# A change to a kernel

A Trainium2 kernel in raw Bass. Each change is traced through the code before it is run; then its result is given, and at the end why.

## The inputs

From the reference program:

~~~python
kernel_name = 'mk_xattn_ffn_d1_seqx_r2_3bedf5'
~~~

The reference program's inputs, by name, type and shape:

~~~text
x: float32 [4, 2048, 512]
ctx_1024: float32 [4, 154, 512]
L0_xattn_Wq: float32 [512, 1024]
L0_xattn_Wkv: float32 [512, 2048]
L0_xattn_Wout: float32 [1024, 512]
L0_xattn_bout: float32 [512]
L0_ffn_w1: float32 [2048, 512]
L0_ffn_b1: float32 [2048]
L0_ffn_w2: float32 [512, 2048]
L0_ffn_b2: float32 [512]
L0_ffn_gamma: float32 [512]
L0_ffn_beta: float32 [512]
~~~

## The kernel

This version passes the check below.

~~~python
import concourse.bass as bass
from concourse import mybir
from contextlib import ExitStack
FP32 = mybir.dt.float32
BF16 = mybir.dt.bfloat16
I16 = mybir.dt.int16
ALU = mybir.AluOpType
ACT = mybir.ActivationFunctionType
AX = mybir.AxisListType
P = 128
B, S, D = 4, 2048, 512
HID = 2048
KV = 154
INNER = 1024
T = B * S // P
KD, KH, KI = D // P, HID // P, INNER // P
HALF = HID // 2
BODY = 8
TURNS = T // BODY
TAIL = KV - P
NB = B * (TAIL + 1)
WELEMS = HID * D
EPS = 1e-5
QMAX = 127.0
OFFSET = 2 ** 14
ROUND = 1.5 * 2 ** 23
MAGIC = ROUND + OFFSET
def block_program(nc, x, ctxT, wvT, wout, bout, w1T, b1, w2T, b2, gamma, beta, out, tail_rows):
    es = ExitStack()
    with es:
        def sb(name, shape, dt=FP32):
            return es.enter_context(nc.sbuf_tensor(name, shape, dt))
        def ps(name, shape, dt=FP32):
            return es.enter_context(nc.psum_tensor(name, shape, dt))
        def sem(name):
            return es.enter_context(nc.semaphore(name))
        w1q = sb("w1q", [P, KD, HID], BF16)
        w2q = sb("w2q", [P, KH, D], BF16)
        gamma_b = sb("gamma_b", [P, D])
        beta_b = sb("beta_b", [P, D])
        b2_b = sb("b2_b", [P, D])
        bout_b = sb("bout_b", [P, D])
        b1_b = sb("b1_b", [P, HID])
        attn = sb("attn", [P, 4 * B, D])
        ident = sb("ident", [P, P], BF16)
        x1 = sb("x1", [P, 8, D])
        xb = sb("xb", [P, 8, D])
        hx = sb("hx", [P, 4, D])
        xqT = sb("xqT", [P, 2, KD, P], BF16)
        hid = sb("hid", [P, 2, HID])
        hround = sb("hround", [P, 2, HID])
        hqT = sb("hqT", [P, 2, KH, P], BF16)
        y = sb("y", [P, 4, D])
        stat6 = sb("stat6", [P, 8, 6])
        mv = sb("mv", [P, 8, 2])
        var_e = sb("var_e", [P, 8])
        rstd = sb("rstd", [P, 8])
        xmax = sb("xmax", [P, 8])
        xstep = sb("xstep", [P, 8])
        xscale = sb("xscale", [P, 8])
        xdeq = sb("xdeq", [P, 8])
        hmax = sb("hmax", [P, 8])
        hstep = sb("hstep", [P, 8])
        hscale = sb("hscale", [P, 8])
        hdeq = sb("hdeq", [P, 8])
        neg_half = sb("neg_half", [P, 1])
        flat = xb[:, 2:8, :].rearrange("p r n -> p (r n)")
        ctx = flat[:, 0:KD * B * KV].rearrange("p (k n) -> p k n", k=KD)
        ctx_tail = flat[:, KD * B * KV:KD * (B * KV + NB)]\
            .rearrange("p (k n) -> p k n", k=KD)
        raw = sb("raw", [P, 2 * KI, D])
        wv_raw, wout_raw = raw[:, 0:KI, :], raw[:, KI:2 * KI, :]
        w2_raw = raw[:, :, :].rearrange("p k n -> p (k n)")
        w1_raw = [hid, hround]
        wvo = hqT[:, :, :, :].rearrange("p a k n -> p (a k n)").bitcast(FP32)\
            .rearrange("p (k n) -> p k n", k=KD)
        tail_out = y[0:NB, 0, :]
        pick_mean = y[0:NB, 1, 0:P]
        wpart = sb("wpart", [P, 2, 16])
        wsum = sb("wsum", [P, 2])
        wmean = sb("wmean", [P, 2])
        wscale = sb("wscale", [P, 2])
        ones = sb("ones", [P, P])
        p_ffn1 = ps("p_ffn1", [P, HID])
        p_hT = ps("p_hT", [P, KH, P], BF16)
        p_xT = ps("p_xT", [P, KD, 2 * P], BF16)
        p_y = ps("p_y", [P, D])
        p_mean = p_xT[:, :, :].rearrange("p k n -> p (k n)").bitcast(FP32)
        p_wsum = p_hT[:, :, :].rearrange("p k n -> p (k n)").bitcast(FP32)
        ins_loaded = [sem(f"ins_loaded{i}") for i in range(KI)]
        ctx_loaded = sem("ctx_loaded")
        w1_loaded = [sem(f"w1_loaded{k}") for k in range(2)]
        w2_loaded = [sem(f"w2_loaded{k}") for k in range(4)]
        vec_loaded = sem("vec_loaded")
        b1_loaded = sem("b1_loaded")
        ones_set, ident_set = sem("ones_set"), sem("ident_set")
        wvo_done, wvo_copied = sem("wvo_done"), sem("wvo_copied")
        ctx_means, tail_gathered = sem("ctx_means"), sem("tail_gathered")
        attn_done, attn_copied = sem("attn_done"), sem("attn_copied")
        mean_done, mean_copied = sem("mean_done"), sem("mean_copied")
        pick_set = sem("pick_set")
        tail_stored = sem("tail_stored")
        attn_spread = [sem(f"attn_spread{b}") for b in range(B)]
        wparts_done = [sem(f"wparts_done{j}") for j in range(2)]
        wsum_done = [sem(f"wsum_done{j}") for j in range(2)]
        wtotal_done = [sem(f"wtotal_done{j}") for j in range(2)]
        wmean_done = [sem(f"wmean_done{j}") for j in range(2)]
        wscale_done = [sem(f"wscale_done{j}") for j in range(2)]
        wround_act = [sem(f"wround_act{j}") for j in range(2)]
        wround_dve = [sem(f"wround_dve{j}") for j in range(2)]
        wq_ready = [sem(f"wq_ready{j}") for j in range(2)]
        x_loaded = [sem(f"x_loaded{r}") for r in range(8)]
        x1_ready, xb_ready = sem("x1_ready"), sem("xb_ready")
        bn_done, stats_ready = sem("bn_done"), sem("stats_ready")
        var_e_done, rstd_ready = sem("var_e_done"), sem("rstd_ready")
        xstd_done, xgamma_done, xnormed = sem("xstd_done"), sem("xgamma_done"), sem("xnormed")
        xmax_done, xstep_done, xscale_ready = sem("xmax_done"), sem("xstep_done"), sem("xscale_ready")
        xdeq_ready, xround_done = sem("xdeq_ready"), sem("xround_done")
        xT_done, xqT_ready = sem("xT_done"), sem("xqT_ready")
        ffn1_done, bias_done, gelu_done = sem("ffn1_done"), sem("bias_done"), sem("gelu_done")
        hmax_done, hstep_done, hscale_ready = sem("hmax_done"), sem("hstep_done"), sem("hscale_ready")
        hdeq_ready, hround_done = sem("hdeq_ready"), sem("hround_done")
        hT_done, hqT_ready = sem("hT_done"), sem("hqT_ready")
        ffn2_done, y_ready = sem("ffn2_done"), sem("y_ready")
        y_stored = [sem(f"y_stored{r}") for r in range(4)]
        def col(t, c):
            return t[:, c % 8:c % 8 + 1]
        def live(i, c, ahead):
            return not isinstance(i, int) or 0 <= BODY * i + c + ahead < T
        def run(eng, step, first=0):
            for c in range(first, BODY):
                step(0, c)
            with eng.Fori(1, TURNS - 1) as i:
                for c in range(BODY):
                    step(i, c)
            for c in range(BODY):
                step(TURNS - 1, c)
            for c in range(3):
                step(TURNS, c)
        def w_piece(j, n):
            return w1_raw[n // 2][:, n % 2, :] if j == 0 else w2_raw[:, n * HID:(n + 1) * HID]
        def wq_piece(j, n):
            return w1q[:, n, :] if j == 0 else w2q[:, 4 * n:4 * n + 4, :].rearrange("p k n -> p (k n)")
        block = es.enter_context(nc.Block())
        @block.sync
        def _(sp):
            def load_x(t):
                sp.dma_start(x1[:, t, :], x[t * P:(t + 1) * P, :]).then_inc(x_loaded[t], 16)
            for k in range(KI):
                sp.dma_start(wv_raw[:, k, :], wvT[k * P:(k + 1) * P, :]).then_inc(ins_loaded[k], 16)
            sp.dma_start(bout_b[:, :], bout.partition_broadcast(P)).then_inc(vec_loaded, 16)
            for k in range(2):
                for h in range(2):
                    sp.dma_start(w1_raw[k][:, h, :], w1T[(2 * k + h) * P:(2 * k + h + 1) * P, :])\
                        .then_inc(w1_loaded[k], 16)
            for v, t in ((gamma_b, gamma), (beta_b, beta), (b2_b, b2)):
                sp.dma_start(v[:, :], t.partition_broadcast(P)).then_inc(vec_loaded, 16)
            for t in range(6):
                load_x(t)
            def load_w2(k):
                sp.dma_start(raw[:, 4 * k:4 * k + 4, :],
                             w2T[k * 4 * P:(k + 1) * 4 * P, :].rearrange("(k p) n -> p k n", p=P))\
                    .then_inc(w2_loaded[k], 16)
            def spread_tail(b):
                mean = tail_rows[B * TAIL + b, :]
                sp.dma_start(attn[0:TAIL, 4 * b + 1, :], tail_rows[b * TAIL:(b + 1) * TAIL, :])\
                    .then_inc(attn_spread[b], 16)
                sp.dma_start(attn[TAIL:P, 4 * b + 1, :], mean.partition_broadcast(P - TAIL))\
                    .then_inc(attn_spread[b], 16)
                for r in ((2, 3) if b else (3,)):
                    sp.dma_start(attn[:, 4 * b + r, :], mean.partition_broadcast(P))\
                        .then_inc(attn_spread[b], 16)
            sp.wait_ge(wvo_done, 4)
            for k in range(4):
                load_w2(k)
            sp.dma_start(b1_b[:, :], b1.partition_broadcast(P)).then_inc(b1_loaded, 16)
            sp.wait_ge(attn_copied, 1)
            sp.dma_start(tail_rows, tail_out).then_inc(tail_stored, 16)
            sp.wait_ge(tail_stored, 16)
            spread_tail(0)
            load_x(6)
            load_x(7)
            for b in range(1, B):
                spread_tail(b)
            def step(i, c):
                s = BODY * i + c
                if live(i, c, 8):
                    sp.wait_ge(xb_ready, s + 1)
                    sp.dma_start(x1[:, c, :], x[bass.ds((s + 8) * P, P), :]).then_inc(x_loaded[c], 16)
                if live(i, c, -3):
                    sp.wait_ge(y_ready, s - 2)
                    sp.dma_start(out[bass.ds((s - 3) * P, P), :], y[:, (c - 3) % 4, :])\
                        .then_inc(y_stored[(c - 3) % 4], 16)
            run(sp, step)
            for r in range(4):
                sp.wait_ge(y_stored[r], 16 * (T // 4))
        @block.gpsimd
        def _(pool):
            pool.memset(ones[:, :], 1.0).then_inc(ones_set, 1)
            pool.memset(neg_half[:, :], -0.5).then_inc(ones_set, 1)
            pool.memset(ident[:, :], 0.0).then_inc(ident_set, 1)
            pool.wait_ge(ident_set, 1)
            pool.affine_select(out=ident[:, :], in_=ident[:, :], compare_op=ALU.not_equal, fill=1.0,
                               base=0, pattern=[[-1, P]], channel_multiplier=1).then_inc(ident_set, 1)
            pool.memset(pick_mean, 0.0).then_inc(pick_set, 1)
            pool.wait_ge(pick_set, 1)
            pool.affine_select(out=pick_mean, in_=pick_mean, compare_op=ALU.not_equal, fill=1.0,
                               base=-(B * TAIL), pattern=[[0, P]], channel_multiplier=1).then_inc(pick_set, 1)
            def add_attention(i, c):
                tok, r = (i, c + 2) if c + 2 < BODY else (i + 1, c + 2 - BODY)
                if isinstance(tok, int):
                    tok = tok % TURNS
                at = 2 * tok + r if r < 2 else 4 * (tok // 2) + 2
                if isinstance(tok, int):
                    a = attn[:, at, :]
                else:
                    a = attn[:, bass.ds(at, 1), :].rearrange("p a n -> p (a n)")
                pool.tensor_tensor(x1[:, c, :], x1[:, c, :], a, ALU.add).then_inc(x1_ready, 1)
            def factor(t, c):
                pool.tensor_scalar(col(var_e, c), mv[:, c % 8, 1:2], 1.0 + EPS, EPS * EPS,
                                   ALU.mult, ALU.add).then_inc(var_e_done, 1)
                pool.wait_ge(var_e_done, t + 1)
                pool.tensor_tensor(col(rstd, c), col(var_e, c), neg_half[:, :], ALU.pow)\
                    .then_inc(rstd_ready, 1)
            def affine(t, c):
                h = hx[:, c % 4, :]
                pool.wait_ge(xstd_done, t + 1)
                pool.tensor_tensor(h, h, gamma_b[:, :], ALU.mult).then_inc(xgamma_done, 1)
                pool.wait_ge(xgamma_done, t + 1)
                pool.tensor_tensor(h, h, beta_b[:, :], ALU.add).then_inc(xnormed, 1)
            def round_h(t, c):
                pool.wait_ge(xscale_ready, t + 1)
                pool.tensor_tensor(col(xdeq, c), col(xstep, c), wmean[:, 0:1], ALU.mult)\
                    .then_inc(xdeq_ready, 1)
                h = hx[:, c % 4, :]
                pool.tensor_scalar(h, h, col(xscale, c), MAGIC, ALU.mult, ALU.add)\
                    .then_inc(xround_done, 1)
            def hidden_deq(t, c):
                pool.tensor_tensor(col(hdeq, c), col(hstep, c), wmean[:, 1:2], ALU.mult)\
                    .then_inc(hdeq_ready, 1)
            def add_b2(t, c, slot_used):
                pool.wait_ge(xstd_done, t + 1)
                if slot_used:
                    pool.wait_ge(y_ready, t - 7)
                pool.tensor_tensor(xb[:, c % 8, :], x1[:, c % 8, :], b2_b[:, :], ALU.add)\
                    .then_inc(xb_ready, 1)
            def first_sum(t):
                pool.wait_ge(x_loaded[t], 16)
                add_attention(0, t)
            def first_factor(t):
                pool.wait_ge(stats_ready, t + 1)
                factor(t, t)
            pool.wait_ge(ones_set, 2)
            pool.wait_ge(mean_copied, 1)
            first_sum(0)
            first_sum(1)
            first_factor(0)
            pool.wait_ge(vec_loaded, 64)
            affine(0, 0)
            first_factor(1)
            pool.wait_ge(wmean_done[0], 1)
            round_h(0, 0)
            first_sum(2)
            first_sum(3)
            round_h(1, 1)
            first_factor(2)
            first_sum(4)
            first_factor(3)
            affine(2, 2)
            round_h(2, 2)
            affine(3, 3)
            first_sum(5)
            round_h(3, 3)
            first_factor(4)
            pool.wait_ge(wmean_done[1], 1)
            pool.wait_ge(hstep_done, 1)
            hidden_deq(0, 0)
            add_b2(0, 0, False)
            affine(4, 4)
            first_sum(6)
            first_factor(5)
            add_b2(1, 1, False)
            pool.wait_ge(attn_copied, 1 + B)
            for b in range(B):
                pool.wait_ge(attn_spread[b], 64 if b else 48)
            round_h(4, 4)
            first_sum(7)
            def step(i, c):
                s = BODY * i + c
                if live(i, c, 1) and live(i, c, -4):
                    round_h(s + 1, c + 1)
                n, r = i + (c + 6) // BODY, (c + 6) % BODY
                if live(i, c, -2) and live(i, c, -3):
                    pool.wait_ge(hstep_done, s - 1)
                if live(i, c, 6):
                    pool.wait_ge(x_loaded[r], 16 * (n + 1))
                if live(i, c, 4):
                    pool.wait_ge(stats_ready, s + 5)
                if live(i, c, -2) and live(i, c, -3):
                    hidden_deq(s - 2, c - 2)
                if live(i, c, 6):
                    add_attention(n, r)
                if live(i, c, 4):
                    factor(s + 4, c + 4)
                if live(i, c, 0):
                    add_b2(s, c, live(i, c, -8))
                if live(i, c, 3):
                    affine(s + 3, c + 3)
            run(pool, step, 2)
        @block.scalar
        def _(act):
            for k in range(KI):
                act.dma_start(wout_raw[:, k, :], wout[k * P:(k + 1) * P, :]).then_inc(ins_loaded[k], 16)
            act.dma_start(ctx[:, :, :], ctxT.rearrange("(k p) n -> p k n", p=P)).then_inc(ctx_loaded, 16)
            for m in range(KD):
                act.wait_ge(wvo_done, m + 1)
                nc.scalar.activation(wvo[:, m, :], p_ffn1[:, m * D:(m + 1) * D], ACT.Copy)\
                    .then_inc(wvo_copied, 1)
            def round_weights(j, n):
                act.wait_ge(wscale_done[j], 1)
                nc.scalar.activation(wq_piece(j, n).bitcast(I16), w_piece(j, n), ACT.Copy,
                                     scale=wscale[:, j:j + 1]).then_inc(wround_act[j], 1)
            def evac_x(t, c):
                act.wait_ge(xT_done, t + 1)
                nc.scalar.activation(xqT[:, c % 2, :, :], p_xT[:, :, 0:P].bitcast(I16),
                                     ACT.Copy, bias=-float(OFFSET)).then_inc(xqT_ready, 1)
            round_weights(0, 0)
            round_weights(0, 1)
            act.wait_ge(mean_done, 1)
            nc.scalar.activation(attn[:, 2, :], p_mean, ACT.Copy).then_inc(mean_copied, 1)
            for n in range(8):
                if n % 2 == 0:
                    act.wait_ge(w2_loaded[n // 2], 16)
                if n >= 1:
                    act.wait_ge(wparts_done[1], n)
                nc.scalar.activation(y[:, 2:4, :], raw[:, 2 * n:2 * n + 2, :], ACT.Abs,
                                     accum_out=wpart[:, 1, n:n + 1]).then_inc(wparts_done[1], 1)
            evac_x(0, 0)
            round_weights(1, 0)
            round_weights(1, 1)
            def gelu(t, c, h):
                act.wait_ge(bias_done, 2 * t + h + 1)
                g = hid[:, c % 2, h * HALF:(h + 1) * HALF]
                nc.scalar.activation(g, g, ACT.Gelu).then_inc(gelu_done, 1)
            gelu(0, 0, 0)
            evac_x(1, 1)
            gelu(0, 0, 1)
            round_weights(1, 3)
            def step(i, c):
                s = BODY * i + c
                if live(i, c, -2):
                    for h in range(2):
                        act.wait_ge(hT_done, 2 * (s - 2) + h + 1)
                        if h == 0 and live(i, c, -4):
                            act.wait_ge(ffn2_done, s - 3)
                        nc.scalar.activation(hqT[:, c % 2, 8 * h:8 * h + 8, :],
                                             p_hT[:, 8 * h:8 * h + 8, :].bitcast(I16),
                                             ACT.Copy, bias=-float(OFFSET)).then_inc(hqT_ready, 1)
                if live(i, c, -1):
                    act.wait_ge(hscale_ready, s)
                    if live(i, c, -3):
                        act.wait_ge(hT_done, 2 * (s - 2))
                    nc.scalar.activation(hround[:, (c - 1) % 2, :], hid[:, (c - 1) % 2, :], ACT.Copy,
                                         scale=col(hscale, c - 1), bias=MAGIC).then_inc(hround_done, 1)
                if live(i, c, 0):
                    gelu(s, c, 0)
                if live(i, c, 1):
                    if live(i, c, -1):
                        act.wait_ge(ffn1_done, 2 * s)
                    evac_x(s + 1, c + 1)
                if live(i, c, 0):
                    gelu(s, c, 1)
            run(act, step, 1)
        @block.vector
        def _(dve):
            dve.wait_ge(ctx_loaded, 16)
            for b in range(B):
                nc.vector.tensor_reduce(ctx_tail[:, :, B * TAIL + b], ctx[:, :, b * KV:(b + 1) * KV], AX.X, ALU.add)\
                    .then_inc(ctx_means, 1)
                nc.vector.tensor_copy(ctx_tail[:, :, b * TAIL:(b + 1) * TAIL],
                                      ctx[:, :, b * KV + P:(b + 1) * KV]).then_inc(tail_gathered, 1)
            dve.wait_ge(ctx_means, B)
            nc.vector.tensor_scalar(ctx_tail[:, :, B * TAIL:NB], ctx_tail[:, :, B * TAIL:NB],
                                    1.0 / KV, None, ALU.mult).then_inc(tail_gathered, 1)
            def mean(j, parts):
                dve.wait_ge(wparts_done[j], parts)
                nc.vector.tensor_reduce(wsum[:, j:j + 1], wpart[:, j, 0:parts], AX.X, ALU.add)\
                    .then_inc(wsum_done[j], 1)
                dve.wait_ge(wtotal_done[j], 1)
                nc.vector.tensor_scalar(wmean[:, j:j + 1], p_wsum[:, j * D:j * D + 1], 1.0 / WELEMS, EPS,
                                        ALU.mult, ALU.max).then_inc(wmean_done[j], 1)
                dve.wait_ge(wmean_done[j], 1)
                nc.vector.reciprocal(wscale[:, j:j + 1], wmean[:, j:j + 1]).then_inc(wscale_done[j], 1)
            def round_weights(j, n):
                dve.wait_ge(wscale_done[j], 1)
                nc.vector.tensor_scalar(wq_piece(j, n).bitcast(I16), w_piece(j, n), wscale[:, j:j + 1], None,
                                        ALU.mult).then_inc(wround_dve[j], 1)
            def clip(j, n):
                nc.vector.tensor_scalar(wq_piece(j, n), wq_piece(j, n).bitcast(I16), -1.0, 1.0, ALU.max, ALU.min)\
                    .then_inc(wq_ready[j], 1)
            for k in range(2):
                dve.wait_ge(w1_loaded[k], 32)
                nc.vector.tensor_reduce(wpart[:, 0, 8 * k:8 * k + 8],
                                        w1_raw[k][:, :, :].rearrange("p h (a n) -> p (h a) n", n=D),
                                        AX.X, ALU.add, apply_absolute_value=True).then_inc(wparts_done[0], 8)
            mean(0, 16)
            round_weights(0, 2)
            round_weights(0, 3)
            dve.wait_ge(wround_dve[0], 1)
            clip(0, 2)
            dve.wait_ge(vec_loaded, 16)
            dve.wait_ge(attn_done, 1)
            nc.vector.tensor_tensor(tail_out, p_y[0:NB, :], bout_b[0:NB, :], ALU.add).then_inc(attn_copied, 1)
            def attn_rows(b):
                dve.wait_ge(attn_done, b + 2)
                nc.vector.tensor_tensor(attn[:, 4 * b, :], p_ffn1[:, b * D:(b + 1) * D], bout_b[:, :], ALU.add)\
                    .then_inc(attn_copied, 1)
            def standardise(t, c):
                nc.vector.tensor_scalar(hx[:, c % 4, :], x1[:, c % 8, :],
                                        mv[:, c % 8, 0:1], col(rstd, c),
                                        ALU.subtract, ALU.mult).then_inc(xstd_done, 1)
            def h_max(t, c):
                dve.wait_ge(xnormed, t + 1)
                nc.vector.tensor_reduce(col(xmax, c), hx[:, c % 4, :], AX.X, ALU.max,
                                        apply_absolute_value=True).then_inc(xmax_done, 1)
            def h_step(t, c):
                dve.wait_ge(xmax_done, t + 1)
                nc.vector.tensor_scalar(col(xstep, c), col(xmax, c), EPS, 1.0 / QMAX,
                                        ALU.max, ALU.mult).then_inc(xstep_done, 1)
            def statistics(t, c):
                dve.wait_ge(x1_ready, t + 1)
                nc.vector.bn_stats(stat6[:, c % 8, :], x1[:, c % 8, :]).then_inc(bn_done, 1)
            def first_stats(t):
                statistics(t, t)
                dve.wait_ge(bn_done, t + 1)
                nc.vector.bn_aggr(mv[:, t, :], stat6[:, t, :]).then_inc(stats_ready, 1)
            def first_standardise(t):
                dve.wait_ge(rstd_ready, t + 1)
                standardise(t, t)
            def first_scale(t):
                h_max(t, t)
                h_step(t, t)
                dve.wait_ge(xstep_done, t + 1)
                nc.vector.reciprocal(col(xscale, t), col(xstep, t)).then_inc(xscale_ready, 1)
            def first_affine(t):
                h = hx[:, t, :]
                dve.wait_ge(xstd_done, t + 1)
                nc.vector.tensor_tensor(h, h, gamma_b[:, :], ALU.mult).then_inc(xgamma_done, 1)
                dve.wait_ge(xgamma_done, t + 1)
                nc.vector.tensor_tensor(h, h, beta_b[:, :], ALU.add).then_inc(xnormed, 1)
            def bias(c, s, h):
                dve.wait_ge(ffn1_done, 2 * s + h + 1)
                nc.vector.scalar_tensor_tensor(hid[:, c % 2, h * HALF:(h + 1) * HALF],
                                               p_ffn1[:, h * HALF:(h + 1) * HALF], col(xdeq, c),
                                               b1_b[:, h * HALF:(h + 1) * HALF], ALU.mult, ALU.add)\
                    .then_inc(bias_done, 1)
            def gelu_max(t, c):
                dve.wait_ge(gelu_done, 2 * (t + 1))
                nc.vector.tensor_reduce(col(hmax, c), hid[:, c % 2, :], AX.X, ALU.max,
                                        apply_absolute_value=True).then_inc(hmax_done, 1)
                dve.wait_ge(hmax_done, t + 1)
                nc.vector.tensor_scalar(col(hstep, c), col(hmax, c), EPS, 1.0 / QMAX,
                                        ALU.max, ALU.mult).then_inc(hstep_done, 1)
                dve.wait_ge(hstep_done, t + 1)
                nc.vector.reciprocal(col(hscale, c), col(hstep, c)).then_inc(hscale_ready, 1)
            dve.wait_ge(wround_dve[0], 2)
            clip(0, 3)
            for n in range(2):
                dve.wait_ge(wround_act[0], n + 1)
                clip(0, n)
            attn_rows(0)
            first_stats(0)
            first_stats(1)
            first_standardise(0)
            attn_rows(1)
            first_scale(0)
            first_standardise(1)
            first_affine(1)
            mean(1, 8)
            first_scale(1)
            first_stats(2)
            attn_rows(2)
            attn_rows(3)
            first_stats(3)
            first_standardise(2)
            dve.wait_ge(b1_loaded, 16)
            dve.wait_ge(xdeq_ready, 1)
            bias(0, 0, 0)
            first_standardise(3)
            bias(0, 0, 1)
            first_scale(2)
            gelu_max(0, 0)
            dve.wait_ge(xdeq_ready, 2)
            bias(1, 1, 0)
            bias(1, 1, 1)
            first_scale(3)
            first_stats(4)
            round_weights(1, 2)
            for n in range(2):
                dve.wait_ge(wround_act[1], n + 1)
                clip(1, n)
            dve.wait_ge(wround_act[1], 3)
            clip(1, 3)
            dve.wait_ge(wround_dve[1], 1)
            clip(1, 2)
            dve.wait_ge(xT_done, 1)
            first_standardise(4)
            gelu_max(1, 1)
            first_stats(5)
            dve.wait_ge(xdeq_ready, 3)
            dve.wait_ge(hround_done, 1)
            bias(2, 2, 0)
            bias(2, 2, 1)
            first_scale(4)
            dve.wait_ge(xT_done, 2)
            first_standardise(5)
            first_stats(6)
            first_stats(7)
            def step(i, c):
                s = BODY * i + c
                if live(i, c, 3):
                    dve.wait_ge(rstd_ready, s + 4)
                    if live(i, c, -1):
                        dve.wait_ge(xT_done, s)
                    standardise(s + 3, c + 3)
                if live(i, c, -3):
                    dve.wait_ge(ffn2_done, s - 2)
                    dve.wait_ge(hdeq_ready, s - 2)
                    dve.wait_ge(xb_ready, s - 2)
                    if live(i, c, -7):
                        dve.wait_ge(y_stored[(c - 3) % 4], 16 * (2 * i + (c - 3) // 4))
                    nc.vector.scalar_tensor_tensor(y[:, (c - 3) % 4, :], p_y[:, :], col(hdeq, c - 3),
                                                   xb[:, (c - 3) % 8, :], ALU.mult, ALU.add)\
                        .then_inc(y_ready, 1)
                if live(i, c, -1):
                    gelu_max(s - 1, c - 1)
                if live(i, c, 0):
                    dve.wait_ge(xdeq_ready, s + 1)
                    if live(i, c, -2):
                        dve.wait_ge(hround_done, s - 1)
                    bias(c, s, 0)
                if live(i, c, 2):
                    h_max(s + 2, c + 2)
                if live(i, c, 5):
                    statistics(s + 5, c + 5)
                if live(i, c, 2):
                    h_step(s + 2, c + 2)
                if live(i, c, 0):
                    bias(c, s, 1)
                if live(i, c, 2):
                    dve.wait_ge(xstep_done, s + 3)
                    if live(i, c, 5):
                        dve.wait_ge(bn_done, s + 6)
                    nc.vector.reciprocal(col(xscale, c + 2), col(xstep, c + 2)).then_inc(xscale_ready, 1)
                if live(i, c, 5):
                    nc.vector.bn_aggr(mv[:, (c + 5) % 8, :], stat6[:, (c + 5) % 8, :]).then_inc(stats_ready, 1)
            run(dve, step, 3)
        @block.tensor
        def _(pe):
            def transpose_h(t, c):
                pe.wait_ge(xround_done, t + 1)
                low = hx[:, c % 4, :].bitcast(BF16).rearrange("p (n two) -> p n two", two=2)[:, :, 0]
                for k in range(KD):
                    tr = nc.tensor.transpose(p_xT[:, k, 0:P], low[:, k * P:(k + 1) * P], ident[:, :])
                tr.then_inc(xT_done, 1)
            for k in range(KI):
                pe.wait_ge(ins_loaded[k], 32)
                for m in range(KD):
                    mm = nc.tensor.matmul(p_ffn1[:, m * D:(m + 1) * D], wv_raw[:, k, m * P:(m + 1) * P],
                                          wout_raw[:, k, :], start=(k == 0), stop=(k == KI - 1))
                    if k == KI - 1:
                        mm.then_inc(wvo_done, 1)
            pe.wait_ge(ones_set, 1)
            pe.wait_ge(wsum_done[0], 1)
            nc.tensor.matmul(p_wsum[:, 0:1], ones[:, :], wsum[:, 0:1], start=True, stop=True)\
                .then_inc(wtotal_done[0], 1)
            pe.wait_ge(tail_gathered, B + 1)
            for k in range(KD):
                pe.wait_ge(wvo_copied, k + 1)
                mm = nc.tensor.matmul(p_y[0:NB, :], ctx_tail[:, k, :], wvo[:, k, :],
                                      start=(k == 0), stop=(k == KD - 1))
            mm.then_inc(attn_done, 1)
            for b in range(B):
                for k in range(KD):
                    mm = nc.tensor.matmul(p_ffn1[:, b * D:(b + 1) * D], ctx[:, k, b * KV:b * KV + P],
                                          wvo[:, k, :], start=(k == 0), stop=(k == KD - 1))
                    if b == 0 and k == 1:
                        pe.wait_ge(pick_set, 2)
                        pe.wait_ge(attn_copied, 1)
                        nc.tensor.matmul(p_mean, pick_mean, tail_out, start=True, stop=True)\
                            .then_inc(mean_done, 1)
                    if b == B - 1 and k == 1:
                        pe.wait_ge(ident_set, 2)
                        transpose_h(0, 0)
                        pe.wait_ge(wsum_done[1], 1)
                        nc.tensor.matmul(p_wsum[:, D:D + 1], ones[:, :], wsum[:, 1:2], start=True, stop=True)\
                            .then_inc(wtotal_done[1], 1)
                mm.then_inc(attn_done, 1)
            def step(i, c):
                s = BODY * i + c
                if live(i, c, -2):
                    pe.wait_ge(hround_done, s - 1)
                    if not live(i, c, -3):
                        pe.wait_ge(wmean_done[1], 1)
                    else:
                        pe.wait_ge(hqT_ready, 2 * (s - 2))
                    low = hround[:, c % 2, :].bitcast(BF16).rearrange("p (n two) -> p n two", two=2)[:, :, 0]
                    for k in range(KH):
                        tr = nc.tensor.transpose(p_hT[:, k, :], low[:, k * P:(k + 1) * P], ident[:, :])
                        if k % 8 == 7:
                            tr.then_inc(hT_done, 1)
                if live(i, c, 0):
                    if not live(i, c, -1):
                        pe.wait_ge(wq_ready[0], KD)
                    pe.wait_ge(xqT_ready, s + 1)
                    for n in range(4):
                        if not live(i, c, -1):
                            pe.wait_ge(attn_copied, 2 + n)
                        if n % 2 == 0 and live(i, c, -1):
                            pe.wait_ge(bias_done, 2 * (s - 1) + n // 2 + 1)
                        for k in range(KD):
                            mm = nc.tensor.matmul(p_ffn1[:, n * D:(n + 1) * D], xqT[:, c % 2, k, :],
                                                  w1q[:, k, n * D:(n + 1) * D], start=(k == 0), stop=(k == KD - 1))
                        if n % 2 == 1:
                            mm.then_inc(ffn1_done, 1)
                if live(i, c, 1):
                    pe.wait_ge(xqT_ready, s + 1)
                    transpose_h(s + 1, c + 1)
                if live(i, c, -2):
                    if not live(i, c, -3):
                        pe.wait_ge(wq_ready[1], 4)
                    else:
                        pe.wait_ge(y_ready, s - 2)
                    for k in range(KH):
                        if k % 8 == 0:
                            pe.wait_ge(hqT_ready, 2 * (s - 2) + k // 8 + 1)
                        mm = nc.tensor.matmul(p_y[:, :], hqT[:, c % 2, k, :], w2q[:, k, :],
                                              start=(k == 0), stop=(k == KH - 1))
                    mm.then_inc(ffn2_done, 1)
            run(pe, step)
def kernel(x, ctx_1024, L0_xattn_Wq, L0_xattn_Wkv, L0_xattn_Wout, L0_xattn_bout,
           L0_ffn_w1, L0_ffn_b1, L0_ffn_w2, L0_ffn_b2, L0_ffn_gamma, L0_ffn_beta):
    import numpy as np
    import concourse.bacc as bacc
    from concourse.bass_utils import run_bass_kernel_spmd
    f = np.ascontiguousarray
    ctx = np.asarray(ctx_1024)
    arrays = {
        "x": f(np.roll(np.asarray(x).reshape(B * S, D), -2 * P, axis=0)),
        "ctxT": f(ctx.reshape(B * KV, D).T),
        "wvT": f(np.asarray(L0_xattn_Wkv)[:, INNER:].T),
        "wout": f(np.asarray(L0_xattn_Wout)),
        "bout": f(np.asarray(L0_xattn_bout)),
        "w1T": f(np.asarray(L0_ffn_w1).T),
        "b1": f(np.asarray(L0_ffn_b1)),
        "w2T": f(np.asarray(L0_ffn_w2).T),
        "b2": f(np.asarray(L0_ffn_b2)),
        "gamma": f(np.asarray(L0_ffn_gamma)),
        "beta": f(np.asarray(L0_ffn_beta)),
    }
    nc = bacc.Bacc("TRN2", target_bir_lowering=False, num_devices=1)
    args = {n: nc.dram_tensor(n, a.shape, mybir.dt.from_np(a.dtype), kind="ExternalInput").ap()
            for n, a in arrays.items()}
    out = nc.dram_tensor("out", (B * S, D), FP32, kind="ExternalOutput").ap()
    tail_rows = nc.dram_tensor("tail_rows", (NB, D), FP32, kind="Internal").ap()
    block_program(nc, out=out, tail_rows=tail_rows, **args)
    r = run_bass_kernel_spmd(nc, [arrays], core_ids=[0])
    return np.roll(np.asarray(r.results[0]["out"]), 2 * P, axis=0).reshape(B, S, D)
~~~

## The check

Each version is built for the chip and then run in the instruction-level simulator with its race detector on. The run must end, and the outputs must be finite and agree with the reference within bounds. A version can fail by a data race, a semaphore race, a deadlock, NaN or inf, wrong values, a read of memory that it has not written, or a refusal by the build. The simulator fills memory that was never written with NaN and refuses most reads of bytes that still belong to an earlier tile.

## Change 1, to the kernel above

~~~diff
--- before.py
+++ after.py
@@ -46,7 +46,9 @@
         x1 = sb("x1", [P, 8, D])
         xb = sb("xb", [P, 8, D])
         hx = sb("hx", [P, 4, D])
-        xqT = sb("xqT", [P, 2, KD, P], BF16)
+        xint = sb("xint", [P, D], I16)
+        xq = sb("xq", [P, 2, D], BF16)
+        xqT = sb("xqT", [P, 4, KD, P], BF16)
         hid = sb("hid", [P, 2, HID])
         hround = sb("hround", [P, 2, HID])
         hqT = sb("hqT", [P, 2, KH, P], BF16)
@@ -80,7 +82,7 @@
         wsum = sb("wsum", [P, 2])
         wmean = sb("wmean", [P, 2])
         wscale = sb("wscale", [P, 2])
-        ones = sb("ones", [P, P])
+        ones = y[:, 1, P:2 * P]
         p_ffn1 = ps("p_ffn1", [P, HID])
         p_hT = ps("p_hT", [P, KH, P], BF16)
         p_xT = ps("p_xT", [P, KD, 2 * P], BF16)
@@ -116,7 +118,8 @@
         xstd_done, xgamma_done, xnormed = sem("xstd_done"), sem("xgamma_done"), sem("xnormed")
         xmax_done, xstep_done, xscale_ready = sem("xmax_done"), sem("xstep_done"), sem("xscale_ready")
         xdeq_ready, xround_done = sem("xdeq_ready"), sem("xround_done")
-        xT_done, xqT_ready = sem("xT_done"), sem("xqT_ready")
+        xq_ready = sem("xq_ready")
+        xqT_loaded = [sem(f"xqT_loaded{r}") for r in range(4)]
         ffn1_done, bias_done, gelu_done = sem("ffn1_done"), sem("bias_done"), sem("gelu_done")
         hmax_done, hstep_done, hscale_ready = sem("hmax_done"), sem("hstep_done"), sem("hscale_ready")
         hdeq_ready, hround_done = sem("hdeq_ready"), sem("hround_done")
@@ -125,6 +128,8 @@
         y_stored = [sem(f"y_stored{r}") for r in range(4)]
         def col(t, c):
             return t[:, c % 8:c % 8 + 1]
+        def fourth(i, c):
+            return 16 * (2 * i + c // 4 + 1)
         def live(i, c, ahead):
             return not isinstance(i, int) or 0 <= BODY * i + c + ahead < T
         def run(eng, step, first=0):
@@ -182,21 +187,30 @@
             load_x(7)
             for b in range(1, B):
                 spread_tail(b)
+            def transpose_x(t, c):
+                sp.wait_ge(xq_ready, t + 1)
+                sp.dma_start_transpose(xqT[:, c % 4, :, :], xq[:, c % 2, :]).then_inc(xqT_loaded[c % 4], 16)
+            for t in range(3):
+                transpose_x(t, t)
             def step(i, c):
                 s = BODY * i + c
-                if live(i, c, 8):
-                    sp.wait_ge(xb_ready, s + 1)
-                    sp.dma_start(x1[:, c, :], x[bass.ds((s + 8) * P, P), :]).then_inc(x_loaded[c], 16)
+                if live(i, c, 1) and live(i, c, -2):
+                    if live(i, c, -3):
+                        sp.wait_ge(ffn1_done, 2 * (s - 2))
+                    transpose_x(s + 1, c + 1)
                 if live(i, c, -3):
                     sp.wait_ge(y_ready, s - 2)
                     sp.dma_start(out[bass.ds((s - 3) * P, P), :], y[:, (c - 3) % 4, :])\
                         .then_inc(y_stored[(c - 3) % 4], 16)
+                if live(i, c, 8):
+                    sp.wait_ge(xb_ready, s + 1)
+                    sp.dma_start(x1[:, c, :], x[bass.ds((s + 8) * P, P), :]).then_inc(x_loaded[c], 16)
             run(sp, step)
             for r in range(4):
                 sp.wait_ge(y_stored[r], 16 * (T // 4))
         @block.gpsimd
         def _(pool):
-            pool.memset(ones[:, :], 1.0).then_inc(ones_set, 1)
+            pool.memset(ones, 1.0).then_inc(ones_set, 1)
             pool.memset(neg_half[:, :], -0.5).then_inc(ones_set, 1)
             pool.memset(ident[:, :], 0.0).then_inc(ident_set, 1)
             pool.wait_ge(ident_set, 1)
@@ -228,13 +242,15 @@
                 pool.tensor_tensor(h, h, gamma_b[:, :], ALU.mult).then_inc(xgamma_done, 1)
                 pool.wait_ge(xgamma_done, t + 1)
                 pool.tensor_tensor(h, h, beta_b[:, :], ALU.add).then_inc(xnormed, 1)
-            def round_h(t, c):
+            def narrow_x(i, c):
+                t = BODY * i + c
                 pool.wait_ge(xscale_ready, t + 1)
                 pool.tensor_tensor(col(xdeq, c), col(xstep, c), wmean[:, 0:1], ALU.mult)\
                     .then_inc(xdeq_ready, 1)
-                h = hx[:, c % 4, :]
-                pool.tensor_scalar(h, h, col(xscale, c), MAGIC, ALU.mult, ALU.add)\
-                    .then_inc(xround_done, 1)
+                pool.wait_ge(xround_done, t + 1)
+                if live(i, c, -2):
+                    pool.wait_ge(xqT_loaded[(c - 2) % 4], fourth(i, c - 2))
+                pool.tensor_copy(xq[:, c % 2, :], xint[:, :]).then_inc(xq_ready, 1)
             def hidden_deq(t, c):
                 pool.tensor_tensor(col(hdeq, c), col(hstep, c), wmean[:, 1:2], ALU.mult)\
                     .then_inc(hdeq_ready, 1)
@@ -259,18 +275,18 @@
             affine(0, 0)
             first_factor(1)
             pool.wait_ge(wmean_done[0], 1)
-            round_h(0, 0)
+            narrow_x(0, 0)
             first_sum(2)
             first_sum(3)
-            round_h(1, 1)
+            narrow_x(0, 1)
             first_factor(2)
             first_sum(4)
             first_factor(3)
             affine(2, 2)
-            round_h(2, 2)
+            narrow_x(0, 2)
             affine(3, 3)
             first_sum(5)
-            round_h(3, 3)
+            narrow_x(0, 3)
             first_factor(4)
             pool.wait_ge(wmean_done[1], 1)
             pool.wait_ge(hstep_done, 1)
@@ -283,12 +299,12 @@
             pool.wait_ge(attn_copied, 1 + B)
             for b in range(B):
                 pool.wait_ge(attn_spread[b], 64 if b else 48)
-            round_h(4, 4)
+            narrow_x(0, 4)
             first_sum(7)
             def step(i, c):
                 s = BODY * i + c
                 if live(i, c, 1) and live(i, c, -4):
-                    round_h(s + 1, c + 1)
+                    narrow_x(i, c + 1)
                 n, r = i + (c + 6) // BODY, (c + 6) % BODY
                 if live(i, c, -2) and live(i, c, -3):
                     pool.wait_ge(hstep_done, s - 1)
@@ -320,10 +336,13 @@
                 act.wait_ge(wscale_done[j], 1)
                 nc.scalar.activation(wq_piece(j, n).bitcast(I16), w_piece(j, n), ACT.Copy,
                                      scale=wscale[:, j:j + 1]).then_inc(wround_act[j], 1)
-            def evac_x(t, c):
-                act.wait_ge(xT_done, t + 1)
-                nc.scalar.activation(xqT[:, c % 2, :, :], p_xT[:, :, 0:P].bitcast(I16),
-                                     ACT.Copy, bias=-float(OFFSET)).then_inc(xqT_ready, 1)
+            def round_x(i, c):
+                t = BODY * i + c
+                act.wait_ge(xscale_ready, t + 1)
+                if live(i, c, -1):
+                    act.wait_ge(xq_ready, t)
+                nc.scalar.activation(xint[:, :], hx[:, c % 4, :], ACT.Copy,
+                                     scale=col(xscale, c)).then_inc(xround_done, 1)
             round_weights(0, 0)
             round_weights(0, 1)
             act.wait_ge(mean_done, 1)
@@ -335,7 +354,7 @@
                     act.wait_ge(wparts_done[1], n)
                 nc.scalar.activation(y[:, 2:4, :], raw[:, 2 * n:2 * n + 2, :], ACT.Abs,
                                      accum_out=wpart[:, 1, n:n + 1]).then_inc(wparts_done[1], 1)
-            evac_x(0, 0)
+            round_x(0, 0)
             round_weights(1, 0)
             round_weights(1, 1)
             def gelu(t, c, h):
@@ -343,8 +362,9 @@
                 g = hid[:, c % 2, h * HALF:(h + 1) * HALF]
                 nc.scalar.activation(g, g, ACT.Gelu).then_inc(gelu_done, 1)
             gelu(0, 0, 0)
-            evac_x(1, 1)
+            round_x(0, 1)
             gelu(0, 0, 1)
+            round_x(0, 2)
             round_weights(1, 3)
             def step(i, c):
                 s = BODY * i + c
@@ -364,12 +384,10 @@
                                          scale=col(hscale, c - 1), bias=MAGIC).then_inc(hround_done, 1)
                 if live(i, c, 0):
                     gelu(s, c, 0)
-                if live(i, c, 1):
-                    if live(i, c, -1):
-                        act.wait_ge(ffn1_done, 2 * s)
-                    evac_x(s + 1, c + 1)
                 if live(i, c, 0):
                     gelu(s, c, 1)
+                if live(i, c, 2):
+                    round_x(i, c + 2)
             run(act, step, 1)
         @block.vector
         def _(dve):
@@ -503,7 +521,7 @@
             clip(1, 3)
             dve.wait_ge(wround_dve[1], 1)
             clip(1, 2)
-            dve.wait_ge(xT_done, 1)
+            dve.wait_ge(xround_done, 1)
             first_standardise(4)
             gelu_max(1, 1)
             first_stats(5)
@@ -512,7 +530,7 @@
             bias(2, 2, 0)
             bias(2, 2, 1)
             first_scale(4)
-            dve.wait_ge(xT_done, 2)
+            dve.wait_ge(xround_done, 2)
             first_standardise(5)
             first_stats(6)
             first_stats(7)
@@ -521,7 +539,7 @@
                 if live(i, c, 3):
                     dve.wait_ge(rstd_ready, s + 4)
                     if live(i, c, -1):
-                        dve.wait_ge(xT_done, s)
+                        dve.wait_ge(xround_done, s)
                     standardise(s + 3, c + 3)
                 if live(i, c, -3):
                     dve.wait_ge(ffn2_done, s - 2)
@@ -557,12 +575,6 @@
             run(dve, step, 3)
         @block.tensor
         def _(pe):
-            def transpose_h(t, c):
-                pe.wait_ge(xround_done, t + 1)
-                low = hx[:, c % 4, :].bitcast(BF16).rearrange("p (n two) -> p n two", two=2)[:, :, 0]
-                for k in range(KD):
-                    tr = nc.tensor.transpose(p_xT[:, k, 0:P], low[:, k * P:(k + 1) * P], ident[:, :])
-                tr.then_inc(xT_done, 1)
             for k in range(KI):
                 pe.wait_ge(ins_loaded[k], 32)
                 for m in range(KD):
@@ -572,7 +584,7 @@
                         mm.then_inc(wvo_done, 1)
             pe.wait_ge(ones_set, 1)
             pe.wait_ge(wsum_done[0], 1)
-            nc.tensor.matmul(p_wsum[:, 0:1], ones[:, :], wsum[:, 0:1], start=True, stop=True)\
+            nc.tensor.matmul(p_wsum[:, 0:1], ones, wsum[:, 0:1], start=True, stop=True)\
                 .then_inc(wtotal_done[0], 1)
             pe.wait_ge(tail_gathered, B + 1)
             for k in range(KD):
@@ -590,10 +602,8 @@
                         nc.tensor.matmul(p_mean, pick_mean, tail_out, start=True, stop=True)\
                             .then_inc(mean_done, 1)
                     if b == B - 1 and k == 1:
-                        pe.wait_ge(ident_set, 2)
-                        transpose_h(0, 0)
                         pe.wait_ge(wsum_done[1], 1)
-                        nc.tensor.matmul(p_wsum[:, D:D + 1], ones[:, :], wsum[:, 1:2], start=True, stop=True)\
+                        nc.tensor.matmul(p_wsum[:, D:D + 1], ones, wsum[:, 1:2], start=True, stop=True)\
                             .then_inc(wtotal_done[1], 1)
                 mm.then_inc(attn_done, 1)
             def step(i, c):
@@ -602,6 +612,7 @@
                     pe.wait_ge(hround_done, s - 1)
                     if not live(i, c, -3):
                         pe.wait_ge(wmean_done[1], 1)
+                        pe.wait_ge(ident_set, 2)
                     else:
                         pe.wait_ge(hqT_ready, 2 * (s - 2))
                     low = hround[:, c % 2, :].bitcast(BF16).rearrange("p (n two) -> p n two", two=2)[:, :, 0]
@@ -612,20 +623,17 @@
                 if live(i, c, 0):
                     if not live(i, c, -1):
                         pe.wait_ge(wq_ready[0], KD)
-                    pe.wait_ge(xqT_ready, s + 1)
+                    pe.wait_ge(xqT_loaded[c % 4], fourth(i, c))
                     for n in range(4):
                         if not live(i, c, -1):
                             pe.wait_ge(attn_copied, 2 + n)
                         if n % 2 == 0 and live(i, c, -1):
                             pe.wait_ge(bias_done, 2 * (s - 1) + n // 2 + 1)
                         for k in range(KD):
-                            mm = nc.tensor.matmul(p_ffn1[:, n * D:(n + 1) * D], xqT[:, c % 2, k, :],
+                            mm = nc.tensor.matmul(p_ffn1[:, n * D:(n + 1) * D], xqT[:, c % 4, k, :],
                                                   w1q[:, k, n * D:(n + 1) * D], start=(k == 0), stop=(k == KD - 1))
                         if n % 2 == 1:
                             mm.then_inc(ffn1_done, 1)
-                if live(i, c, 1):
-                    pe.wait_ge(xqT_ready, s + 1)
-                    transpose_h(s + 1, c + 1)
                 if live(i, c, -2):
                     if not live(i, c, -3):
                         pe.wait_ge(wq_ready[1], 4)
~~~

### Trace

1. Hunks in order.
 - Buffers: adds `xint` [P,512] I16 and `xq` [P,2,512] BF16. `xqT` goes from 2 to 4 slots, and `ones` becomes `y[:, 1, P:2 * P]`.
 - Semaphores: `xT_done` and `xqT_ready` are replaced by `xq_ready` and four `xqT_loaded`. `fourth` is a new helper.
 - SP: new `transpose_x`, a prologue of three, and one per step; the `x1` load moves to the end of the step.
 - Pool: `round_h` becomes `narrow_x`, at the same call places.
 - ACT: `evac_x` becomes `round_x`, with prologue calls for tiles 0, 1 and 2, and tile s+2 in each step.
 - DVE: waits on `xT_done` become waits on `xround_done`.
 - PE: `transpose_h` is removed, `ident_set` is awaited later, and the FFN1 wait and slot change.

2. Does the new SBUF fit? Bytes per partition:
 - `w1q` and `w2q` 32768; gamma, beta, b2, bout 8192; `b1_b` 8192; `attn` 32768; `ident` 256.
 - `x1` and `xb` 32768; `hx` 8192; `xint` 1024; `xq` 2048; `xqT` 4096.
 - `hid` and `hround` 32768; `hqT` 8192; `y` 8192; `raw` 32768.
 - `stat6` 192; `mv` 64; ten columns 320; `neg_half` 4; `wpart` 128; the three pairs 24.

 The sum is 212956. The Trainium skill's SBUF page gives about 208 KiB usable, 212992 bytes, so 36 bytes remain. Any rounding of small tensors by the allocator is not visible here. On plain sizes it fits, which also accounts for moving the 512 bytes of `ones`.

3. Does `ones` in `y` collide with another user? `pick_mean` takes columns 0..127 of slot 1, and `ones` takes 128..255. `tail_out` is slot 0, and the `ACT.Abs` scratch is `y[:, 2:4, :]`. Slot 1 is next written for output tile 1, after `ffn2_done` 2. PE issues that matmul after both matmuls on `ones`, and matmuls complete in program order. No overlap in time.

4. Are the new operands legal? `round_x` reads fp32 `hx` in SBUF and writes I16 in SBUF. `narrow_x` copies I16 to BF16 on Pool, SBUF to SBUF. The transposing DMA is issued from SP, has a 2-byte dtype, 128 partitions and an SBUF destination, which meets the DMA page's list. `xq` slot 1 starts 1024 bytes on and each `xqT` slot is 1024 bytes, so the offsets within the tensors are multiples of 32. The base addresses depend on the allocator. All crossbar transposes come from the one SP stream, so the two-stream corruption does not apply.

5. Do the buffer handshakes count correctly? `xqT_loaded[r]` gains 16 per tile in slot r. Tile 8i+c has count 16·(2i + c//4 + 1). For c−2 = −2 Python gives −2//4 = −1, so `fourth` is 32i; tile 8i−2 is the 2i-th in slot 2, so it matches. For c+1 = 8, `fourth(i, 6)` is 16·(2i+2), tile 8i+6, also right. `xq` slot reuse is held by that wait. `xint` reuse is held by `act.wait_ge(xq_ready, t)`. `xqT` slot reuse: tile s+1 waits on `ffn1_done` 2(s−2), which is tile s−3 finished, the previous holder of the slot. These all agree.

6. `hx` reuse: `standardise(s+3)` overwrites the slot of tile s−1 and waits `xround_done` ≥ s, which is `round_x(s−1)`. The affine of a tile precedes its `xscale_ready` through `xnormed` and `xmax`. No race here.

7. Does the prologue make progress now that Pool waits on ACT? Previously `round_h` rounded on Pool and waited only on DVE's `xscale_ready`. Now `narrow_x` has `pool.wait_ge(xround_done, t + 1)`, and only `round_x` on ACT increments it. The queues must be walked together.

8. Tile 0. Pool reaches `narrow_x(0, 0)` and needs `xround_done` 1. ACT gives it at `round_x(0, 0)`, after the eight Abs passes. Those need `w2_loaded`, whose loads SP issues after `wvo_done` 4. `xscale_ready` 1 comes from DVE `first_scale(0)`, which needs `affine(0, 0)`, earlier on Pool. Pool then does `xq_ready` 1, `first_sum(2)` and `first_sum(3)`. SP transposes tile 0, and PE can run FFN1 of tile 0 once `wq_ready[0]` and `attn_copied` arrive. Tile 0 flows.

9. Tile 1 on Pool: the next call is `narrow_x(0, 1)`. It needs `xscale_ready` 2, which DVE gives in `first_scale(1)` after `mean(1, 8)`, and then `xround_done` ≥ 2. The following Pool call is `first_factor(2)`, the only source of `rstd_ready` 3.

10. Who gives `xround_done` 2? ACT order is `round_x(0, 0)`, `round_weights(1, 0)`, `round_weights(1, 1)`, `gelu(0, 0, 0)`, `round_x(0, 1)`. The weight roundings need `wscale_done[1]` from `mean(1, 8)`, which arrives. `gelu(0, 0, 0)` does `act.wait_ge(bias_done, 2 * t + h + 1)`, that is `bias_done` ≥ 1. ACT stands there until DVE executes `bias(0, 0, 0)`.

11. When does DVE reach `bias(0, 0, 0)`? DVE order after `first_scale(1)` is `first_stats(2)`, `attn_rows(2)`, `attn_rows(3)`, `first_stats(3)`, `first_standardise(2)`, then the `b1_loaded` and `xdeq_ready` waits and `bias(0, 0, 0)`. `first_stats(2)` and `first_stats(3)` need `x1_ready` 3 and 4, which Pool gave in step 8. `first_standardise(2)` does `dve.wait_ge(rstd_ready, t + 1)`, that is `rstd_ready` ≥ 3.

12. The ring closes:
 - Pool holds at `xround_done` 2 before `first_factor(2)`.
 - ACT holds at `bias_done` 1 before `round_x(0, 1)`.
 - DVE holds at `rstd_ready` 3 before `bias(0, 0, 0)`.

 Could any value come from elsewhere? `rstd_ready` is incremented only in `factor`, and Pool has called it for tiles 0 and 1 only. `bias_done` is incremented only in `bias`, and `xround_done` only in `round_x`. Each wait sits in its engine's in-order stream, so no later instruction can supply the count.

13. Remaining places. SP would stand at `transpose_x(1, 1)` on `xq_ready` 2, and PE at `xqT_loaded[1]`, both merely downstream. In the removed arrangement ACT's `evac_x(1, 1)` could safely follow `gelu(0, 0, 0)` because Pool did not depend on it. The later ident wait in PE precedes the first `hT` transpose, so it is covered.

14. Weighing. The SBUF total is tight but fits by the printed sizes. Buffer handshakes and counts agree. The three-engine cycle between Pool, ACT and DVE does not depend on timing and is met in the prologue, before any output is stored. The forecast is a deadlock.

Verdict before the run: it deadlocks (chance of passing: 3 in 100).

### Result

The version was refused by the build.

~~~text
AssertionError: ran out of SBUF while allocating tensor wpart (dt.float32[128, 2, 16]); need 128B, have 0B (base=229344, top=229344)
  line 674, in kernel: block_program(nc, out=out, tail_rows=tail_rows, **args)
  line 81, in block_program: wpart = sb("wpart", [P, 2, 16])
  line 32, in sb: return es.enter_context(nc.sbuf_tensor(name, shape, dt))
~~~

## Trying a fix

The build finds 0B left when `wpart` needs 128B, at base=top=229344. Tensors allocated before it total 212804 plain bytes, leaving 16540 for offset and padding: 156 more than the 16384-byte scratch. `xint`, `xq` and two more `xqT` slots add 5120 bytes; moving `ones` saves 512. `wpart` and the three pairs still need 152 plain bytes. `bout_b` can supply 2048 by using `xqT` slots 2 and 3: its last read, `attn_rows(3)`, precedes `first_scale(2)`, whose `xscale_ready` 3 gates `narrow_x(0, 2)` and `transpose_x(2, 2)`. All logic stays. Behind this, the ring of steps 9 to 12 is real: `round_x(0, 1)` stands behind `gelu(0, 0, 0)`. It must move ahead; it needs only `xscale_ready` 2 and `xq_ready` 1, both available without that gelu.

~~~diff
--- before.py
+++ after.py
@@ -40,5 +40,4 @@
         beta_b = sb("beta_b", [P, D])
         b2_b = sb("b2_b", [P, D])
-        bout_b = sb("bout_b", [P, D])
         b1_b = sb("b1_b", [P, HID])
         attn = sb("attn", [P, 4 * B, D])
@@ -50,4 +49,5 @@
         xq = sb("xq", [P, 2, D], BF16)
         xqT = sb("xqT", [P, 4, KD, P], BF16)
+        bout_b = xqT[:, 2:4, :, :].rearrange("p a k n -> p (a k n)").bitcast(FP32)
         hid = sb("hid", [P, 2, HID])
         hround = sb("hround", [P, 2, HID])
@@ -362,6 +362,6 @@
                 g = hid[:, c % 2, h * HALF:(h + 1) * HALF]
                 nc.scalar.activation(g, g, ACT.Gelu).then_inc(gelu_done, 1)
+            round_x(0, 1)
             gelu(0, 0, 0)
-            round_x(0, 1)
             gelu(0, 0, 1)
             round_x(0, 2)
~~~

The alias frees 2048 bytes, ample for the missing tensors with padding. Pool waits for `vec_loaded` 64 before any tile is narrowed, so the bias load has landed before slots 2 and 3 are transposed into. Moving `round_x(0, 1)` breaks the ring: Pool reaches `first_factor(2)`, then DVE reaches `bias(0, 0, 0)`. Walking the later prologue and a steady trip finds no other ring. The transposing DMA's three-dimensional destination and the race detector's view of the alias remain the risks. Chance of passing: 77 in 100.

The patched version passed the check.

The run confirms that the alias of `bout_b` (the first two hunks) and the move of `round_x(0, 1)` (the third) together pass the check, though the patched version was not run on a chip. The alias cures the shortage: it frees 2048 bytes and keeps all four `xqT` slots. It gives up only a separate home for `bout_b`, whose last reader already precedes the transposes into those slots. The run tested neither the alias nor the move alone, so the need for moving `round_x(0, 1)` rests on the walk of the queues.

## Why change 1 failed

The deciding rule comes from the message: a tensor must fit between `base` and `top`. The SBUF page gives only about 208 KiB usable. Of the 156 bytes above the scratch, likely 28 round `neg_half` up to 32; the printed lines do not explain the other 128. Top lies 32 bytes below 224 KiB.

Before the change all tensors summed to 208348 bytes, 4608 fewer, and had room. With `bout_b` inside `xqT` the sum is 210908.

The second fault has its own rule, from the in-order queues: a wait holds back every later increment of its engine. A prologue in which each engine waits for a count that another gives only behind its own wait cannot proceed. Before the change, Pool rounded `hx` itself and had no wait on ACT there, so the place of `evac_x(1, 1)` closed no ring.

On a chip. The build refuses this version, so no program exists and nothing reaches a chip.

The trace in hindsight. Step 2 went wrong, and step 14 repeated it: "36 bytes remain" and "On plain sizes it fits". The addition was right, but "about 208 KiB" was treated as an exact 212992, and the rounding question was raised and then dropped. If allocations round to 32 bytes, as the message's base suggests, `neg_half` adds 28 and the three 8-byte tensors add 72. That 100 alone exceeds 36. Small tensors such as `neg_half = sb("neg_half", [P, 1])` were printed, so such a margin could not close the step.

Steps 8 to 12 describe a ring that the printed code supports, though no run showed it, because the build stopped earlier. The patched version does not have it: `round_x(0, 1)` now stands before `gelu(0, 0, 0)`. The ranking erred in putting this ring first, since allocation precedes any execution.

To carry over. When a change adds SBUF tensors and the byte total ends within a few hundred bytes of the approximate usable size, count rounding of each small tensor and treat the margin as unproven. Rank a likely allocation refusal above any deadlock, since allocation comes first.
